# A change to a kernel

A Trainium2 kernel in raw Bass. Each change is traced through the code before it is run; then its result is given, and at the end why.

## The inputs

The reference program's inputs, by name, type and shape:

~~~text
L0_attn_hidden_states: float32 [4, 256, 512]
L0_attn_Wqkv: float32 [512, 544]
L0_attn_Wo: float32 [512, 512]
L0_ffn_qweight_gu: uint32 [64, 2752]
L0_ffn_qzeros_gu: uint32 [4, 344]
L0_ffn_scales_gu: float32 [4, 2752]
L0_ffn_g_idx_gu: int32 [512]
L0_ffn_qweight_down: uint32 [172, 512]
L0_ffn_qzeros_down: uint32 [10, 64]
L0_ffn_scales_down: float32 [10, 512]
L0_ffn_g_idx_down: int32 [1376]
~~~

## The kernel

This version passes the check below. Parts that the changes do not touch are left out, as marked.

~~~python
from contextlib import ExitStack
import numpy as np
import concourse.bass as bass
from concourse import mybir
F32 = mybir.dt.float32
F32R = mybir.dt.float32r
I32 = mybir.dt.int32
U8 = mybir.dt.uint8
BF16 = mybir.dt.bfloat16
ALU = mybir.AluOpType
ACT = mybir.ActivationFunctionType
AX_X = mybir.AxisListType.X
P = 128
EPS = 1e-5
STEP = 32
def alibi_slopes(n):
    cp2 = 2 ** int(np.floor(np.log2(n)))
    base = 2.0 ** (-2.0 ** (-(np.log2(cp2) - 3)))
    return [float(np.float32(v)) for v in base ** np.arange(1, n + 1, dtype=np.float64)]
class Steps:
    def __init__(self, eng, sem, base=0):
        self.eng, self.sem, self.base, self.n = eng, sem, base, 0
    def did(self, ins):
        ins.then_inc(self.sem, 1)
        self.n += 1
    def wait(self):
        self.eng.wait_ge(self.sem, self.base + self.n)
def macaron_block(nc, x_in, w_qkv, w_o, qw_gu, qz_gu, sc_gu, gi_gu, qw_d, qz_d, sc_d, gi_d, out):
    B, S, D = x_in.shape
    T = B * S
    HD = (w_qkv.shape[1] - D) // 2
    NH = D // HD
    F = qw_d.shape[0] * 8
    G_GU, G_D = sc_gu.shape[0], sc_d.shape[0]
    TT = T // P
    KT = D // P
    NJ = (F + P - 1) // P
    HALF = 4 * P
    NHALF = T // HALF
    SEC = (0, 3, 7, NJ)
    SECW = (SEC[1] * P, (SEC[2] - SEC[1]) * P, F - SEC[2] * P)
    NO = NH // 8
    NU = 3 * NO
    NS = NH // 2
    KP_J = SEC[1]
    ROWS1 = list(range(SEC[1], NJ)) + list(range(SEC[1]))
    SLOPES = alibi_slopes(NH)
    WPR = F // 8
    assert (D, HD, S, TT % 4, NHALF) == (512, 16, 2 * P, 0, 2)
    def jw(j):
        return min(P, F - j * P)
    x_tiles = x_in.rearrange("b (t p) d -> (b t) p d", p=P)
    out_tiles = out.rearrange("b (t p) d -> (b t) p d", p=P)
    spill = [None] + [nc.dram_tensor(f"gate_up_part{n}", (P, 2 * KT * 2 * SECW[n]), F32, kind="Internal").ap()
                      for n in (1, 2)]
    spill_d = nc.dram_tensor("down_part", (P, 2 * 2 * D), F32, kind="Internal").ap()
    s_rows = [nc.dram_tensor(f"scale_rows{n}", (G_GU, 2 * w), F32, kind="Internal").ap()
              for n, w in enumerate(SECW)]
    z_rows = [nc.dram_tensor(f"zero_rows{n}", (G_GU, 2 * w // 4), F32, kind="Internal").ap()
              for n, w in enumerate(SECW)]
    q_rows = nc.dram_tensor("q_rows", (B, 2, P, KT * S), F32, kind="Internal").ap()
    slope_rows = nc.dram_tensor("slope_rows", (2, HD, NS * S), F32, kind="Internal").ap()
    d_rows = nc.dram_tensor("down_rows", (G_D, D + D // 4), F32, kind="Internal").ap()
    at = [(nc.sbuf_base + 255) // 256 * 256]
    def place(name, shape, dt, size):
        t = nc.alloc_sbuf_tensor_at(name, shape, dt, offset=at[0])
        n = int(np.prod(shape[1:])) * size
        at[0] += (n + 63) // 64 * 64
        return t
# ... lines 70 to 75 left out
    xn = place("xn", [P, 2, D], F32, 4)
# ... lines 77 to 89 left out
    gneg = place("gneg", [P, KT + NJ], I32, 4)
    stats = place("stats", [P, 4, 6], F32, 4)
    mv = place("mv", [P, TT, 2], F32, 4)
    hot = place("hot", [P, 2], F32, 4)
    rstd = place("rstd", [P, TT], F32, 4)
    nwt = place("nwt", [P, 2, 4], F32, 4)
    dq_at = at[0]
    raw = place("raw", [P, 3, 2 * P], I32, 4)
    raw_d = place("raw_d", [P, 2, D], I32, 4)
    wf = place("wf", [P, 2, D], F32, 4)
    zs = [place(f"zs{n}", [P, KT, 2, w], U8, 1) for n, w in enumerate(SECW)]
    at[0] = max(at[0], dq_at + 4 * (KT * (D + 9 * HD) + KT * D + KT * S))
    ff_at = at[0] = (at[0] + 255) // 256 * 256
# ... lines 103 to 149 left out
    with ctx:
        bank = [ctx.enter_context(nc.psum_tensor(f"bank{n}", [P, 512], F32)) for n in range(6)]
        wide = ctx.enter_context(nc.psum_tensor("bank6_7", [P, 1024], F32))
# ... lines 153 to 155 left out
        def sem(name):
            return ctx.enter_context(nc.semaphore(name))
        x_in_s = [sem(f"x_loaded{n}") for n in range(5)]
        z_in = sem("gate_up_zeros_loaded")
        zd_in = sem("down_zeros_loaded")
# ... lines 161 to 172 left out
        s_ok = [sem(f"scale_rows_in_dram{n}") for n in range(3)]
        z_ok = [sem(f"zero_rows_in_dram{n}") for n in range(3)]
        d_rows_ok = sem("down_rows_in_dram")
        gathered = [sem(f"rows_gathered{n}") for n in range(3)]
        d_gathered = [sem(f"down_rows_gathered{j}") for j in range(NJ)]
        low4_ok = sem("nibble_mask_ready")
        gu_w = sem("gate_up_weight")
        gu_hi = sem("gate_up_hi_ready")
        gu_lo = sem("gate_up_lo_ready")
        d_w = sem("down_weight")
        d_hi = sem("down_hi_ready")
        d_lo = sem("down_lo_ready")
        spilled = sem("tail_spilled")
# ... lines 186 to 189 left out
        xn_ok = sem("xn_ready")
        tr_ok = sem("xn_transposed")
# ... lines 192 to 196 left out
        h_ok = sem("h_done")
        h_hi = sem("h_hi_ready")
        h_lo = sem("h_lo_ready")
        down_ok = sem("down_done")
        sum_ok = sem("token_tile_summed")
        x_upd = sem("x_updated")
        k_base = sem("k_base_ready")
        v_ones = sem("v_ones_set")
        masks_ok = sem("partition_masks_ready")
        tables_ok = sem("mask_tables_ready")
        causal_f = sem("causal_mask_made")
        hot_ok = sem("table_operand_set")
        slopes_set = sem("slopes_set")
# ... lines 210 to 242 left out
        def tile_no(kind, s, t):
            return {"ffn": 4 * s + t + (8 if s >= 2 else 0), "attn": 8 + 2 * s + t}[kind]
        def jt(s, p):
            return ROWS1[p] if s == 1 else p
        def score_units(b, n):
            first = 2 + n if b == 1 else 4 * n // 3
            count = 1 + (n == 8) if b == 1 else 1 + (n % 3 == 2)
            return [] if b >= B or n > 8 else range(first, first + count)
        def ln_bank(b, t):
            return bank[6 + t] if b == 0 else (bank[7 - t] if b == 1 else bank[t])
        def kv_bank(b):
            return bank[6 + b] if b < 2 else bank[0]
        def q_bank(b, h):
            return bank[6 + h] if b == 0 else (bank[7 - h] if b == 1 else bank[1 - h])
        def out_bank(b, t):
            return bank[6 + t] if b == B - 1 else (bank[1 - t] if b == 0 else bank[t])
        def sums_bank(g):
            return bank[2 + g % 2]
        def normed(b):
            return xa if b == B - 1 else at_t[:, b % 2, :, :]
        def section(j):
            n = 0 if j < SEC[1] else (1 if j < SEC[2] else 2)
            return n, slice((j - SEC[n]) * P, (j - SEC[n]) * P + jw(j))
        def w_gu(part, kt, gu, j):
            n, cols = section(j)
            return w_sec[n][:, part, kt, gu, cols]
        def gu_weights(part, j):
            n, cols = section(j)
            return w_sec[n][:, part, :, :, cols]
        def gu_product(j):
            return wide[:, 0:8 * jw(j)].rearrange("p (k g n) -> p k g n", k=KT, g=2)
        def d_weights(part, j):
            return w_d[0:jw(j), j, part, :]
        def tr_bank(s, t):
            return bank[t] if s == 0 else bank[6 + t % 2]
        @block.sync
        def _(sp):
            def load_raw(j):
                if j >= 3:
                    sp.wait_ge(gu_w, j - 2)
                for e in range(2):
                    src = bass.AP(qw_gu.tensor, j * P, [[2 * F, D // 8], [F, 2], [1, jw(j)]])
                    dst = raw[64 * e:64 * e + 64, j % 3, 0:2 * jw(j)].rearrange("p (g n) -> p g n", g=2)
                    sp.dma_start(dst, src).then_inc(raw_in[j % 3], 16)
            def load_raw_d(j):
                if j >= 2:
                    sp.wait_ge(d_w, j - 1)
                src = bass.AP(qw_d.tensor, j * (P // 8) * D, [[D, jw(j) // 8], [0, 8], [1, D]])
                sp.dma_start(raw_d[0:jw(j), j % 2, :], src).then_inc(raw_d_in[j % 2], 16)
            for t in range(4):
                sp.dma_start(x[:, t, :], x_tiles[t]).then_inc(x_in_s[t], 16)
# ... lines 294 to 301 left out
            for n in (1, 2):
                cols = z8[0:2 * G_GU, SEC[n] * P:SEC[n] * P + SECW[n]].bitcast(F32)
                sp.dma_start(z_rows[n].rearrange("r (g n) -> (r g) n", g=2), cols).then_inc(z_ok[n], 16)
            sp.wait_ge(z_bytes[2], 1)
            sp.dma_start(d_rows[:, D:D + D // 4], z8[32:32 + G_D, 0:D].bitcast(F32)).then_inc(d_rows_ok, 16)
            load_raw_d(1)
            for j in range(3, NJ + 1):
                if j < NJ:
                    load_raw(j)
                load_raw_d(j - 1)
                if j == 4:
                    for t in range(4, TT):
                        sp.dma_start(x[:, t, :], x_tiles[t]).then_inc(x_in_s[4], 16)
            sp.wait_ge(d_lo, NJ)
            sp.wait_ge(gu_lo, NJ)
            qkv_rows = w_qkv.rearrange("(k p) n -> p k n", p=P)
            sp.dma_start(wqkv[:, :, 0:D], qkv_rows[:, :, 0:D]).then_inc(aw_in, 16)
            sp.dma_start(wqkv[:, :, D + 8 * HD:D + 9 * HD], qkv_rows[:, :, D + HD:D + 2 * HD])\
                .then_inc(aw_in, 16)
            for c in (0, 2, 3, 4, 6, 7):
                cols = slice(D + c * HD, D + (c + 1) * HD)
                sp.dma_start(wqkv[:, :, cols], qkv_rows[:, :, D:D + HD]).then_inc(aw_in, 16)
            wo_rows = w_o.rearrange("(m o r) n -> m r o n", m=4, o=NO)
            for m in range(4):
# ... lines 326 to 342 left out
            def constant_rows(b):
                dst = qp[b][:, :, :].bitcast(F32).rearrange("p h q -> p (h q)")
                for s in range(2):
                    sp.dma_start(dst[64 * s + 16:64 * s + 32, :], slope_rows[s]).then_inc(q_in[b], 16)
            def q_to_dram(b, h):
                sp.wait_ge(a_qhi, 2 * b + h + 1)
                sp.wait_ge(a_qlo, 2 * b + h + 1)
                for part in range(2):
                    sp.dma_start(q_rows[b, part, :, 2 * h * S:2 * (h + 1) * S],
                                 qst[:, part, 2 * h:2 * h + 2, :].bitcast(F32).rearrange("p m q -> p (m q)"))\
                        .then_inc(q_out[b], 16)
            def q_to_rows(b, h):
                sp.wait_ge(q_out[b], 64 if b == 1 else 32 * (h + 1))
                dst = qp[b][:, :, :].bitcast(F32).rearrange("p (o m) q -> p o (m q)", o=NO)
                for s in range(2):
                    for row0, part in ((0, 0), (32, 1), (48, 0)):
                        src = bass.AP(q_rows.tensor, ((2 * b + part) * P + HD * s) * KT * S + 2 * h * S,
                                      [[KT * S, HD], [2 * HD * KT * S, NO], [1, 2 * S]])
                        rows = dst[64 * s + row0:64 * s + row0 + HD, :, 2 * h * S:2 * (h + 1) * S]
                        sp.dma_start(rows, src).then_inc(q_in[b], 16)
# ... lines 363 to 399 left out
        def _(pool):
# ... lines 401 to 413 left out
            def groups(cols, count):
                g, neg = gidx[:, cols], gneg[:, cols]
                st.did(nc.gpsimd.tensor_scalar(neg, g, 0.0, float(count), ALU.is_lt, ALU.mult))
                st.wait()
                st.did(nc.gpsimd.tensor_tensor(g, neg, g, ALU.add))
                st.wait()
                st.did(nc.gpsimd.tensor_scalar(g, g, float(count - 1), 0.0, ALU.min, ALU.max))
            def group_of(col):
                return bass.IndirectOffsetOnAxis(ap=gidx[:, col:col + 1], axis=0)
            def gather_scales(n, kt):
                s = w_sec[n][:, 0, kt, :, :].rearrange("p g n -> p (g n)").bitcast(F32)
                nc.gpsimd.indirect_dma_start(s, None, s_rows[n], group_of(kt)).then_inc(gathered[n], 16)
            def gather_zeros(n, kt):
                z = zs[n][:, kt, :, :].rearrange("p g n -> p (g n)").bitcast(F32)
                nc.gpsimd.indirect_dma_start(z, None, z_rows[n], group_of(kt)).then_inc(gathered[n], 16)
            def gather_down(j):
                row = bass.IndirectOffsetOnAxis(ap=gidx[0:jw(j), KT + j:KT + j + 1], axis=0)
                dst = w_d[0:jw(j), j, :, :].rearrange("p a n -> p (a n)")[:, 0:D + D // 4].bitcast(F32)
                nc.gpsimd.indirect_dma_start(dst, None, d_rows, row).then_inc(d_gathered[j], 16)
# ... lines 433 to 439 left out
            for kt in range(KT):
                gather_zeros(0, kt)
            pool.wait_ge(gi_d_in, 32)
            groups(slice(KT, KT + NJ), G_D)
            st.wait()
            pool.wait_ge(s_ok[1], 16)
            for kt in range(KT):
                gather_scales(1, kt)
                if kt == 0:
                    pool.wait_ge(z_ok[1], 16)
                gather_zeros(1, kt)
                if kt == 1:
                    pool.wait_ge(d_rows_ok, 32)
                    gather_down(0)
            gather_down(1)
            gather_down(2)
            pool.wait_ge(s_ok[2], 16)
            pool.wait_ge(z_ok[2], 16)
            for kt in range(KT):
                gather_scales(2, kt)
                gather_zeros(2, kt)
            gather_down(3)
            for j in range(4, NJ):
                gather_down(j)
            pool.wait_ge(d_lo, NJ)
            pool.wait_ge(gu_lo, NJ)
            for c in (1, 5):
                nc.gpsimd.memset(wqkv[:, :, D + c * HD:D + (c + 1) * HD], 0.0).then_inc(w_zeros, 1)
            pool.wait_ge(spilled, 32)
            pool.wait_ge(d_spilled, 16)
            pool.wait_ge(down_ok, NJ + 2)
            pool.wait_ge(w_zeros, 2)
            nc.gpsimd.memset(kp[64:128, :, 0, :].bitcast(F32), 0.0).then_inc(k_gaps, 1)
            pool.wait_ge(k_gaps, 1)
            nc.gpsimd.memset(kp[0:64, :, 1, :].bitcast(F32), 0.0).then_inc(k_gaps, 1)
            pool.wait_ge(up_ok, NJ + 4)
            pool.wait_ge(k_gaps, 2)
            pool.wait_ge(slopes_ok, 4)
            nc.gpsimd.tensor_copy(qp_a[:, :, :],
                                  slope_in[:, :].unsqueeze(2).to_broadcast([P, NS, S])).then_inc(slopes_wide, 1)
# ... lines 480 to 484 left out
            nc.gpsimd.affine_select(out=steps[:, :], in_=kconst[:, :], compare_op=ALU.is_ge, fill=0.0, base=-2 * STEP - 1,
                                    pattern=[[-1, S]], channel_multiplier=STEP).then_inc(steps_ok, 1)
            pool.wait_ge(steps_ok, 1)
            st.did(nc.gpsimd.iota(kconst[:, :], [[1, S]], base=-P, channel_multiplier=0,
                                  allow_small_or_imprecise_dtypes=True))
            pool.wait_ge(masks_ok, 3)
            st.wait()
            far = vp[:, :, :, :, :].rearrange("p b t u d -> p (b t u d)")[:, 0:S]
# ... lines 493 to 511 left out
        def _(act):
            gu3 = sc_gu.rearrange("r (g n) -> r g n", g=2)
            def scale_rows(n, cols, src):
                act.dma_start(s_rows[n].rearrange("r (g n) -> r g n", g=2)[:, :, cols], gu3[:, :, src])\
                    .then_inc(s_ok[n], 16)
            act.dma_start(zw[0:2 * G_GU, :], qz_gu.rearrange("r (g w) -> (r g) w", g=2)).then_inc(z_in, 16)
            for e in range(2):
                act.dma_start(graw[64 * e:64 * e + 64, :], gi_gu.rearrange("(r k) -> r k", k=2 * KT))\
                    .then_inc(gi_in, 16)
            scale_rows(0, slice(0, SECW[0]), slice(0, SECW[0]))
            act.dma_start(zw[32:32 + G_D, 0:D // 8], qz_d).then_inc(zd_in, 16)
            whole = F // P
            act.dma_start(gidx[:, KT:KT + whole], gi_d[0:whole * P].rearrange("(j p) -> p j", p=P),
# ... lines 525 to 531 left out
            scale_rows(2, slice(0, SECW[2]), slice(SEC[2] * P, F))
            act.dma_start(d_rows[:, 0:D], sc_d).then_inc(d_rows_ok, 16)
            def xt_high(s, t):
                act.wait_ge(tr_ok, tile_no("ffn", s, t) + 1)
                src = tr_bank(s, t)[:, :].rearrange("p (k n) -> p k n", k=KT)
                nc.scalar.copy(xt[:, 0, :, t * P:(t + 1) * P], src).then_inc(xt_hi, 1)
            def gu_high(j):
                act.wait_ge(gu_w, j + 1)
                nc.scalar.copy(gu_weights(0, j), gu_product(j)).then_inc(gu_hi, 1)
            def d_high(j):
                act.wait_ge(d_w, j + 1)
                nc.scalar.copy(d_weights(0, j), wf[0:jw(j), j % 2, :]).then_inc(d_hi, 1)
            def silu(s, p):
                n = NJ * s + p
                act.wait_ge(gate_ok, n + 1)
                if n >= 2:
                    act.wait_ge(h_ok, n - 1)
                if n == 0:
                    for done in z_ok:
                        act.wait_ge(done, 16)
                    act.wait_ge(d_rows_ok, 32)
                nc.scalar.activation(sil[0:jw(jt(s, p)), n % 2, :], gate_ps[0:jw(jt(s, p)), :], ACT.Silu)\
                    .then_inc(sil_ok, 1)
            def h_high(s, p):
                n = NJ * s + p
                act.wait_ge(h_ok, n + 1)
                if n >= 2:
                    act.wait_ge(down_ok, n - 1)
                nc.scalar.copy(hs[0:jw(jt(s, p)), n % 2, 0, :], hf[0:jw(jt(s, p)), n % 2, :]).then_inc(h_hi, 1)
            def x_copy(b, t):
                act.wait_ge(tr_ok, tile_no("attn", b, t) + 1)
                nc.scalar.copy(xa[:, :, t * P:(t + 1) * P],
                               ln_bank(b, t)[:, :].rearrange("p (k n) -> p k n", k=KT)).then_inc(a_xt, 1)
            def k_high(b):
                act.wait_ge(a_kv, b + 1)
                if b >= 2:
                    act.wait_ge(m_in[b - 2], 64)
                else:
                    act.wait_ge(a_kp, 2 * b)
                nc.scalar.copy(two[:, 0, :], kv_bank(b)[:, 0:S]).then_inc(a_khi, 1)
            def q_high(b, h):
                act.wait_ge(a_q, 2 * b + h + 1)
                if b >= 1 and h == 0:
                    act.wait_ge(q_out[b - 1], 64)
                src = q_bank(b, h)[:, :].rearrange("p (m q) -> p m q", m=2)
                nc.scalar.activation(qst[:, 0, 2 * h:2 * h + 2, :], src, ACT.Copy, scale=HD ** -0.5)\
                    .then_inc(a_qhi, 1)
            def max_high(b):
                act.wait_ge(a_mt, b + 1)
                act.wait_ge(a_kp, 2 * min(b + 2, B))
                nc.scalar.copy(two[0:NH, 0, :], bank[6][0:NH, 0:S]).then_inc(a_mhi, 1)
            def max_to_rows(b):
                act.wait_ge(a_mhi, b + 1)
                act.wait_ge(a_mlo, b + 1)
                act.wait_ge(q_in[b], 16 * 14)
                for s in range(2):
                    for r in range(2):
                        act.dma_start(qp[b][64 * s + 18 + r:64 * s + 19 + r, :, :].bitcast(F32),
                                      two[s:NH:2, r, :].bitcast(F32)).then_inc(m_in[b], 16)
            def exps(b, n):
                o, u = divmod(n, 3)
                g, e = NO * b + o, NU * b + n
                if u < 2 and g >= 2:
                    act.wait_ge(a_near, g - 1)
                if u == 2 and g >= 1:
                    act.wait_ge(a_pv, g)
                for s in range(2):
                    act.wait_ge(a_st, 2 * e + s + 1)
                    dst = pt[o % 2][:, 2 * u:2 * u + 2, s, :] if u < 2 else pt_far[:, :, s, :]
                    src = bank[4 + s][:, :].rearrange("p (h q) -> p h q", h=2 if u < 2 else 4)
                    nc.scalar.activation(dst, src, ACT.Exp).then_inc(a_exp, 1)
            def even_heads(g):
                act.wait_ge(a_pv, g + 1)
                if g >= 1:
                    act.wait_ge(a_norm, g)
                for dst, m in ((num, 4), (den, 5)):
                    nc.scalar.activation(dst[:, :], sums_bank(g)[:, 0:S], ACT.Copy, scale=pmask[:, m:m + 1])\
                        .then_inc(a_even, 1)
            for t in range(4):
                xt_high(0, t)
            act.wait_ge(z_unpacked[1], 8)
            nc.scalar.copy(z8[0:2 * G_GU, SECW[0]:F], zi[0:2 * G_GU, SECW[0]:F]).then_inc(z_bytes[1], 1)
            act.wait_ge(z_unpacked[2], 8)
            nc.scalar.copy(z8[32:32 + G_D, 0:D], zi[32:32 + G_D, 0:D]).then_inc(z_bytes[2], 1)
            gu_high(0)
            gu_high(1)
            for j in range(NJ):
                silu(0, j)
                if j + 2 < NJ:
                    gu_high(j + 2)
                if j + 1 == NJ:
                    d_high(j)
                    xt_high(1, 0)
                    xt_high(1, 1)
                h_high(0, j)
                if j + 1 < NJ:
                    d_high(j)
            for t in range(2, 4):
                xt_high(1, t)
            for j in range(NJ):
                silu(1, j)
                h_high(1, j)
                if j == 2:
                    act.wait_ge(d_lo, NJ)
# ... lines 636 to 694 left out
        def _(dve):
            st = Steps(dve, dve_step)
            def moments(tiles):
                for t in tiles:
                    st.did(nc.vector.bn_stats(stats[:, t % 4, :], x[:, t, :]))
                st.wait()
                for t in tiles:
                    st.did(nc.vector.bn_aggr(mv[:, t, :], stats[:, t % 4, :]))
            def rstd_seed(half):
                a, u, y = nwt[:, 0, :], nwt[:, 1, :], rstd[:, 4 * half:4 * half + 4]
                st.wait()
                st.did(nc.vector.tensor_scalar(a, mv[:, 4 * half:4 * half + 4, 1], EPS, None, ALU.add))
                st.wait()
                st.did(nc.vector.tensor_scalar(u.bitcast(I32), a.bitcast(I32), 1, None,
                                               ALU.logical_shift_right))
                st.wait()
                st.did(nc.vector.tensor_scalar(y.bitcast(I32), u.bitcast(I32), -1.0, float(0x5f3759df),
                                               ALU.mult, ALU.add))
                st.did(nc.vector.tensor_scalar(a, a, -0.5, None, ALU.mult))
            def rstd_step(half):
                a, u, y = nwt[:, 0, :], nwt[:, 1, :], rstd[:, 4 * half:4 * half + 4]
                st.wait()
                st.did(nc.vector.tensor_tensor(u, y, y, ALU.mult))
                st.wait()
                st.did(nc.vector.tensor_tensor(u, u, a, ALU.mult))
                st.wait()
                st.did(nc.vector.scalar_tensor_tensor(out=y, in0=u, scalar=1.5, in1=y, op0=ALU.add,
                                                      op1=ALU.mult))
            def rstds(half):
                rstd_seed(half)
                for _ in range(3):
                    rstd_step(half)
                st.wait()
            def xn_tile(n, tile, spread=False):
                if n >= 2:
                    dve.wait_ge(tr_ok, n - 1)
                dst, src = xn[:, n % 2, :], x[:, tile, :]
                if spread:
                    dst = dst.rearrange("p (k e r) -> p k e r", k=KT, e=2)
                    src = src.rearrange("p (r k e) -> p k e r", k=KT, e=2)
                nc.vector.tensor_scalar(dst, src, mv[:, tile, 0:1],
                                        rstd[:, tile:tile + 1], ALU.subtract, ALU.mult).then_inc(xn_ok, 1)
            def xt_low(s, t):
                dve.wait_ge(xt_hi, 4 * s + t + 1)
                src = tr_bank(s, t)[:, :].rearrange("p (k n) -> p k n", k=KT)
                nc.vector.tensor_tensor(xt[:, 1, :, t * P:(t + 1) * P], src,
                                        xt[:, 0, :, t * P:(t + 1) * P].bitcast(F32), ALU.subtract)\
                    .then_inc(xt_lo, 1)
            def ffn_xn(s, t):
                xn_tile(tile_no("ffn", s, t), 4 * (s % 2) + t, spread=True)
            def gu_weight(j):
                n, cols = section(j)
                dve.wait_ge(raw_in[j % 3], 32 * (j // 3 + 1))
                words = raw[:, j % 3, 0:2 * jw(j)]
                st.did(nc.vector.tensor_scalar(words, words, shifts[:, 0:1], low4[:, :].bitcast(I32),
                                               ALU.logical_shift_right, ALU.bitwise_and))
                dve.wait_ge(gathered[n], 128)
                if j >= 1:
                    dve.wait_ge(gu_lo, j)
                st.wait()
                q = words.bitcast(U8).rearrange("p (g n k) -> p k g n", g=2, k=KT)
                w = gu_product(j)
                st.did(nc.vector.scalar_tensor_tensor(out=w, in0=q, scalar=1.0, in1=zs[n][:, :, :, cols],
                                                      op0=ALU.subtract, op1=ALU.subtract))
                st.wait()
                nc.vector.tensor_tensor(w, w, gu_weights(0, j).bitcast(F32), ALU.mult).then_inc(gu_w, 1)
            def gu_low(j):
                dve.wait_ge(gu_hi, j + 1)
                nc.vector.tensor_tensor(gu_weights(1, j), gu_product(j), gu_weights(0, j).bitcast(F32),
                                        ALU.subtract).then_inc(gu_lo, 1)
            def d_weight(j):
                dve.wait_ge(raw_d_in[j % 2], 16 * (j // 2 + 1))
                words, w = raw_d[0:jw(j), j % 2, :], wf[0:jw(j), j % 2, :]
                st.did(nc.vector.tensor_scalar(words, words, shifts[0:jw(j), 1:2], 15,
                                               ALU.logical_shift_right, ALU.bitwise_and))
                dve.wait_ge(d_gathered[j], 16)
                if j >= 2:
                    dve.wait_ge(d_lo, j - 1)
                st.wait()
                st.did(nc.vector.scalar_tensor_tensor(out=w, in0=words, scalar=1.0,
                                                      in1=d_weights(1, j).bitcast(U8)[:, 0:D],
                                                      op0=ALU.subtract, op1=ALU.subtract))
                st.wait()
                nc.vector.tensor_tensor(w, w, d_weights(0, j).bitcast(F32), ALU.mult).then_inc(d_w, 1)
            def d_low(j):
                dve.wait_ge(d_hi, j + 1)
                nc.vector.tensor_tensor(d_weights(1, j), wf[0:jw(j), j % 2, :], d_weights(0, j).bitcast(F32),
                                        ALU.subtract).then_inc(d_lo, 1)
            def h_mul(s, p):
                n = NJ * s + p
                dve.wait_ge(up_ok, n + 1)
                dve.wait_ge(sil_ok, n + 1)
                if n >= 2:
                    dve.wait_ge(h_hi, n - 1)
                nc.vector.tensor_tensor(hf[0:jw(jt(s, p)), n % 2, :], sil[0:jw(jt(s, p)), n % 2, :],
                                        up_ps[0:jw(jt(s, p)), :], ALU.mult).then_inc(h_ok, 1)
            def h_low(s, p):
                n = NJ * s + p
                dve.wait_ge(h_hi, n + 1)
                nc.vector.tensor_tensor(hs[0:jw(jt(s, p)), n % 2, 1, :], hf[0:jw(jt(s, p)), n % 2, :],
                                        hs[0:jw(jt(s, p)), n % 2, 0, :].bitcast(F32), ALU.subtract)\
                    .then_inc(h_lo, 1)
            def ffn_out(s, tiles=range(4)):
                for t in tiles:
                    dve.wait_ge(*((sum_ok, 3 * s + t + 1) if t < 3 else (down_ok, NJ * (s + 1))))
                    r = x[:, 4 * (s % 2) + t, :]
                    nc.vector.scalar_tensor_tensor(out=r, in0=acc[t][:, :], scalar=0.5, in1=r,
                                                   op0=ALU.mult, op1=ALU.add).then_inc(x_upd, 1)
            dve.wait_ge(pool_step, 1)
            st.did(nc.vector.tensor_scalar(shifts[:, 0:1], pid[:, 0:1], 64, 4, ALU.bitwise_and,
# ... lines 805 to 807 left out
            dve.wait_ge(low4_ok, 1)
            def unpack(n, rows, lo, hi):
                z = zi[rows, 8 * lo:8 * hi].rearrange("p (w e) -> p w e", e=8)
                for e in range(8):
                    nc.vector.tensor_scalar(z[:, :, e], zw[rows, lo:hi], 4 * e, 15,
                                            ALU.logical_shift_right, ALU.bitwise_and)\
                        .then_inc(z_unpacked[n], 1)
            dve.wait_ge(z_in, 16)
            unpack(0, slice(0, 2 * G_GU), 0, SECW[0] // 8)
            dve.wait_ge(z_unpacked[0], 8)
            nc.vector.tensor_copy(z8[0:2 * G_GU, 0:SECW[0]], zi[0:2 * G_GU, 0:SECW[0]]).then_inc(z_bytes[0], 1)
            dve.wait_ge(gi_in, 32)
            for e in range(2):
                rows = slice(64 * e, 64 * e + 64)
                nc.vector.tensor_copy(gidx[rows, 0:KT], graw[rows, e:2 * KT:2]).then_inc(gi_sel, 1)
            for t in range(4):
                dve.wait_ge(x_in_s[t], 16)
                st.did(nc.vector.bn_stats(stats[:, t, :], x[:, t, :]))
            st.wait()
            for t in range(4):
                st.did(nc.vector.bn_aggr(mv[:, t, :], stats[:, t, :]))
            rstds(0)
            ffn_xn(0, 0)
            ffn_xn(0, 1)
            for t in range(4):
                xt_low(0, t)
                if t < 2:
                    ffn_xn(0, t + 2)
            unpack(1, slice(0, 2 * G_GU), SECW[0] // 8, F // 8)
            dve.wait_ge(zd_in, 16)
            unpack(2, slice(32, 32 + G_D), 0, D // 8)
            for j in range(2):
                gu_weight(j)
                gu_low(j)
            for j in range(NJ):
                if j + 1 < NJ:
                    if j + 2 < NJ:
                        gu_weight(j + 2)
                    h_mul(0, j)
                    d_weight(j)
                    if j + 2 < NJ:
                        gu_low(j + 2)
                    h_low(0, j)
                    d_low(j)
                else:
                    d_weight(j)
                    for t in range(2):
                        xt_low(1, t)
                        ffn_xn(1, t + 2)
                    h_mul(0, j)
                    d_low(j)
                    h_low(0, j)
                if NJ - 8 <= j < NJ - 4:
                    if j == NJ - 8:
                        dve.wait_ge(x_in_s[4], 64)
                    moments(range(j - NJ + 12, j - NJ + 13))
                if j == NJ - 4:
                    rstd_seed(1)
                if j in (NJ - 4, NJ - 3):
                    rstd_step(1)
                if j == NJ - 2:
                    rstd_step(1)
                    st.wait()
                    ffn_xn(1, 0)
                    ffn_xn(1, 1)
            for t in range(2, 4):
                xt_low(1, t)
            ffn_out(0)
            def partition_masks():
                block, pair = pid[:, 1:2], pid[:, 2:3]
                st.did(nc.vector.tensor_scalar(block, pid[:, 0:1], 63, 4, ALU.bitwise_and,
# ... lines 879 to 897 left out
            def key_steps():
                row, thr, far = pid[:, 1:2], kmask[:, 0:1], kmask[:, 1:2]
                st.did(nc.vector.tensor_scalar(row, pid[:, 0:1], 63, 0, ALU.bitwise_and, ALU.logical_shift_right))
                st.wait()
                st.did(nc.vector.tensor_copy(thr, row))
                st.wait()
                st.did(nc.vector.tensor_scalar(far, thr, 20.0, -1e30, ALU.is_ge, ALU.mult))
                st.did(nc.vector.tensor_scalar(pmask[:, 7:8], thr, 28.0, None, ALU.is_lt))
                st.wait()
                nc.vector.tensor_tensor(far, far, pmask[:, 7:8], ALU.mult).then_inc(masks_ok, 1)
                nc.vector.tensor_scalar(thr, thr, -19.0 - P / STEP, float(STEP), ALU.add, ALU.mult)\
                    .then_inc(masks_ok, 1)
# ... lines 910 to 927 left out
            def tables():
                dve.wait_ge(consts, 1)
                dve.wait_ge(causal_f, 1)
                nc.vector.tensor_copy(ident_b[:, :], ident[:, :]).then_inc(tables_ok, 1)
                nc.vector.tensor_copy(causal[:, :], above[:, :]).then_inc(tables_ok, 1)
            def maxima(b, k):
                o, u = divmod(k, 3)
                e = NU * b + k
                if k == 0 and b >= 1:
                    dve.wait_ge(a_mt, b)
                for i in range(2):
                    h0, rows = (4 * o + 2 * i, 4) if u == 0 else (4 * o + 2 * u - 2 + i, 2)
                    dve.wait_ge(a_s, 2 * e + i + 1)
                    nc.vector.tensor_reduce(nm[:, min(u, 1), 2 * h0:2 * h0 + rows],
                                            bank[6 + i][:, :].rearrange("p (h n) -> p h n", h=rows),
                                            AX_X, ALU.max, negate=True).then_inc(a_max, 1)
            def max_low(b):
                dve.wait_ge(a_mhi, b + 1)
                nc.vector.tensor_tensor(two[0:NH, 1, :], bank[6][0:NH, 0:S], two[0:NH, 0, :].bitcast(F32),
                                        ALU.subtract).then_inc(a_mlo, 1)
            def q_low(b, h):
                dve.wait_ge(a_qhi, 2 * b + h + 1)
                src = q_bank(b, h)[:, :].rearrange("p (m q) -> p m q", m=2)
                nc.vector.scalar_tensor_tensor(out=qst[:, 1, 2 * h:2 * h + 2, :], in0=src, scalar=HD ** -0.5,
                                               in1=qst[:, 0, 2 * h:2 * h + 2, :].bitcast(F32),
                                               op0=ALU.mult, op1=ALU.subtract).then_inc(a_qlo, 1)
# ... lines 954 to 978 left out
            def odd_heads(g):
                dve.wait_ge(a_even, 2 * g + 2)
                for dst, m in ((num, 5), (den, 4)):
                    nc.vector.scalar_tensor_tensor(out=dst[:, :], in0=sums_bank(g)[:, S:2 * S],
                                                   scalar=pmask[:, m:m + 1], in1=dst[:, :],
                                                   op0=ALU.mult, op1=ALU.add).then_inc(a_odd, 1)
            def normalise(g):
                b, o = divmod(g, NO)
                dve.wait_ge(a_odd, 2 * g + 2)
                st.did(nc.vector.stream_shuffle(den[:, :], den[:, :], [(r + HD) % (2 * HD) for r in range(2 * HD)]))
                st.wait()
                st.did(nc.vector.reciprocal(den[:, :], den[:, :]))
                st.wait()
                if b >= 2:
                    dve.wait_ge(a_y, 2 * (b - 1))
                nc.vector.tensor_tensor(normed(b)[:, o, :], num[:, :], den[:, :], ALU.mult).then_inc(a_norm, 1)
            def attn_out(b, t):
                dve.wait_ge(a_y, 2 * b + t + 1)
                r = x[:, 2 * b + t, :]
                nc.vector.tensor_tensor(r, r, out_bank(b, t)[:, :], ALU.add).then_inc(a_x, 1)
            for j in range(NJ):
                def units(slot):
                    k = 3 * (j - 6) + slot - 2
                    if 0 <= k < NU:
                        maxima(0, k)
# ... lines 1004 to 1121 left out
                h_mul(3, j)
                h_low(3, j)
            ffn_out(3)
        @block.tensor
        def _(pe):
            def transposes(n, ps):
                pe.wait_ge(xn_ok, n + 1)
                for k in range(KT):
                    ins = nc.tensor.transpose(ps[:, k * P:(k + 1) * P], xn[:, n % 2, k * P:(k + 1) * P],
                                              ident[:, :])
                ins.then_inc(tr_ok, 1)
            def ffn_transposes(s, t):
                if s == 1 and t == 0:
                    pe.wait_ge(gu_lo, NJ)
                if s >= 1 and t >= 2:
                    pe.wait_ge(xt_lo, 4 * s + t - 1)
                transposes(tile_no("ffn", s, t), tr_bank(s, t))
            PARTS = ((0, 0), (1, 0), (0, 1))
            def gate_up(s, p, gu):
                n, j = NJ * s + p, jt(s, p)
# ... lines 1142 to 1146 left out
                if s == 2 and p == 0 and gu == 0:
                    pe.wait_ge(a_exp, 2 * NU * B)
                if n >= 1:
                    pe.wait_ge(*((sil_ok, n) if gu == 0 else (h_ok, n)))
                ps = (gate_ps, up_ps)[gu]
                for k in range(KT):
                    if s == 0 and gu == 0 and k == 0:
                        pe.wait_ge(gu_hi, j + 1)
                        pe.wait_ge(gu_lo, j + 1)
                    for q, (a, b) in enumerate(PARTS):
                        ins = nc.tensor.matmul(ps[0:jw(j), :], w_gu(a, k, gu, j), xt[:, b, k, :],
                                               start=(k == 0 and q == 0), stop=(k == KT - 1 and q == 2))
                ins.then_inc((gate_ok, up_ok)[gu], 1)
            def down(s, p):
                n, j = NJ * s + p, jt(s, p)
# ... lines 1162 to 1234 left out
            def max_transposes(b):
                pe.wait_ge(a_max, 2 * NU * (b + 1))
                for t in range(2):
                    ins = nc.tensor.transpose(bank[6][0:NH, t * P:(t + 1) * P], nm[:, t, :], ident[:, :])
                ins.then_inc(a_mt, 1)
# ... lines 1240 to 1269 left out
            def far_values(g):
                b, o = divmod(g, NO)
                pe.wait_ge(a_sel, 3 * g + 3)
                for u in range(2):
                    for i in range(4):
                        ins = nc.tensor.matmul(sums_bank(g)[32 * i:32 * i + 32, u * S + P:(u + 1) * S],
                                               vp[:, b % 3, 1, u, :], pt_far[:, i, u, :],
                                               start=False, stop=True, skip_group_check=True)
                ins.then_inc(a_pv, 1)
            def project_out(b, t, steps):
                pe.wait_ge(a_norm, NO * b + steps[-1] + 1)
                for k in steps:
                    ins = nc.tensor.matmul(out_bank(b, t)[:, :], normed(b)[:, k, t * P:(t + 1) * P],
                                           wo[:, k, :], start=(k == 0), stop=(k == KT - 1))
                if steps[-1] == KT - 1:
                    ins.then_inc(a_y, 1)
# ... lines 1286 to 1336 left out
                def unit(slot):
                    k = 3 * (j - 6) + slot - 2
                    if 0 <= k < NU:
                        scores(0, k)
# ... lines 1341 to 1415 left out
_INS = ["L0_attn_hidden_states", "L0_attn_Wqkv", "L0_attn_Wo", "L0_ffn_qweight_gu", "L0_ffn_qzeros_gu",
        "L0_ffn_scales_gu", "L0_ffn_g_idx_gu", "L0_ffn_qweight_down", "L0_ffn_qzeros_down",
        "L0_ffn_scales_down", "L0_ffn_g_idx_down"]
def kernel(**inputs):
# ... lines 1420 to 1423 left out
    for name in _INS:
# ... lines 1425 to 1428 left out
        args.append(nc.dram_tensor(f"in_{name}", a.shape, mybir.dt.from_np(a.dtype), kind="ExternalInput").ap())
    shape = inputs["L0_attn_hidden_states"].shape
    out = nc.dram_tensor("out", shape, F32, kind="ExternalOutput").ap()
# ... lines 1432 to 1435 left out
~~~

## The check

Each version is built for the chip and then run in the instruction-level simulator with its race detector on. The run must end, and the outputs must be finite and agree with the reference within bounds. A version can fail by a data race, a semaphore race, a deadlock, NaN or inf, wrong values, a read of memory that it has not written, or a refusal by the build. The simulator fills memory that was never written with NaN and refuses most reads of bytes that still belong to an earlier tile.

## Change 1, to the kernel above

~~~diff
--- before.py
+++ after.py
@@ -93,6 +93,7 @@
     hot = place("hot", [P, 2], F32, 4)
     rstd = place("rstd", [P, TT], F32, 4)
     nwt = place("nwt", [P, 2, 4], F32, 4)
+    shift = place("shift", [P, 4], F32, 4)
     dq_at = at[0]
     raw = place("raw", [P, 3, 2 * P], I32, 4)
     raw_d = place("raw_d", [P, 2, D], I32, 4)
@@ -176,6 +177,9 @@
         gathered = [sem(f"rows_gathered{n}") for n in range(3)]
         d_gathered = [sem(f"down_rows_gathered{j}") for j in range(NJ)]
         low4_ok = sem("nibble_mask_ready")
+        first_w = sem("first_gate_up_weight")
+        first_hi = sem("first_gate_up_hi_ready")
+        first_lo = sem("first_gate_up_lo_ready")
         gu_w = sem("gate_up_weight")
         gu_hi = sem("gate_up_hi_ready")
         gu_lo = sem("gate_up_lo_ready")
@@ -200,6 +204,7 @@
         down_ok = sem("down_done")
         sum_ok = sem("token_tile_summed")
         x_upd = sem("x_updated")
+        shift_ok = sem("norm_shift_ready")
         k_base = sem("k_base_ready")
         v_ones = sem("v_ones_set")
         masks_ok = sem("partition_masks_ready")
@@ -271,6 +276,8 @@
             return w_sec[n][:, part, :, :, cols]
         def gu_product(j):
             return wide[:, 0:8 * jw(j)].rearrange("p (k g n) -> p k g n", k=KT, g=2)
+        def first_product(g):
+            return bank[6 + g][:, :].rearrange("p (k n) -> p k n", k=KT)
         def d_weights(part, j):
             return w_d[0:jw(j), j, part, :]
         def tr_bank(s, t):
@@ -278,8 +285,10 @@
         @block.sync
         def _(sp):
             def load_raw(j):
-                if j >= 3:
-                    sp.wait_ge(gu_w, j - 2)
+                if j >= 4:
+                    sp.wait_ge(gu_w, j - 3)
+                elif j == 3:
+                    sp.wait_ge(first_w, 2)
                 for e in range(2):
                     src = bass.AP(qw_gu.tensor, j * P, [[2 * F, D // 8], [F, 2], [1, jw(j)]])
                     dst = raw[64 * e:64 * e + 64, j % 3, 0:2 * jw(j)].rearrange("p (g n) -> p g n", g=2)
@@ -313,7 +322,7 @@
                     for t in range(4, TT):
                         sp.dma_start(x[:, t, :], x_tiles[t]).then_inc(x_in_s[4], 16)
             sp.wait_ge(d_lo, NJ)
-            sp.wait_ge(gu_lo, NJ)
+            sp.wait_ge(gu_lo, NJ - 1)
             qkv_rows = w_qkv.rearrange("(k p) n -> p k n", p=P)
             sp.dma_start(wqkv[:, :, 0:D], qkv_rows[:, :, 0:D]).then_inc(aw_in, 16)
             sp.dma_start(wqkv[:, :, D + 8 * HD:D + 9 * HD], qkv_rows[:, :, D + HD:D + 2 * HD])\
@@ -462,7 +471,7 @@
             for j in range(4, NJ):
                 gather_down(j)
             pool.wait_ge(d_lo, NJ)
-            pool.wait_ge(gu_lo, NJ)
+            pool.wait_ge(gu_lo, NJ - 1)
             for c in (1, 5):
                 nc.gpsimd.memset(wqkv[:, :, D + c * HD:D + (c + 1) * HD], 0.0).then_inc(w_zeros, 1)
             pool.wait_ge(spilled, 32)
@@ -535,8 +544,17 @@
                 act.wait_ge(tr_ok, tile_no("ffn", s, t) + 1)
                 src = tr_bank(s, t)[:, :].rearrange("p (k n) -> p k n", k=KT)
                 nc.scalar.copy(xt[:, 0, :, t * P:(t + 1) * P], src).then_inc(xt_hi, 1)
+            def xn_scaled(s, t):
+                n = tile_no("ffn", s, t)
+                act.wait_ge(shift_ok, s + 1)
+                if n >= 2:
+                    act.wait_ge(tr_ok, n - 1)
+                dst = xn[:, n % 2, :].rearrange("p (k e r) -> p k e r", k=KT, e=2)
+                src = x[:, 4 * s + t, :].rearrange("p (r k e) -> p k e r", k=KT, e=2)
+                nc.scalar.activation(dst, src, ACT.Identity, bias=shift[:, t:t + 1],
+                                     scale=rstd[:, 4 * s + t:4 * s + t + 1]).then_inc(xn_ok, 1)
             def gu_high(j):
-                act.wait_ge(gu_w, j + 1)
+                act.wait_ge(gu_w, j)
                 nc.scalar.copy(gu_weights(0, j), gu_product(j)).then_inc(gu_hi, 1)
             def d_high(j):
                 act.wait_ge(d_w, j + 1)
@@ -607,13 +625,17 @@
                 for dst, m in ((num, 4), (den, 5)):
                     nc.scalar.activation(dst[:, :], sums_bank(g)[:, 0:S], ACT.Copy, scale=pmask[:, m:m + 1])\
                         .then_inc(a_even, 1)
-            for t in range(4):
-                xt_high(0, t)
             act.wait_ge(z_unpacked[1], 8)
             nc.scalar.copy(z8[0:2 * G_GU, SECW[0]:F], zi[0:2 * G_GU, SECW[0]:F]).then_inc(z_bytes[1], 1)
             act.wait_ge(z_unpacked[2], 8)
             nc.scalar.copy(z8[32:32 + G_D, 0:D], zi[32:32 + G_D, 0:D]).then_inc(z_bytes[2], 1)
-            gu_high(0)
+            for t in range(4):
+                xt_high(0, t)
+                if t < 2:
+                    xn_scaled(0, t + 2)
+            for g in range(2):
+                act.wait_ge(first_w, g + 1)
+                nc.scalar.copy(gu_weights(0, 0)[:, :, g, :], first_product(g)).then_inc(first_hi, 1)
             gu_high(1)
             for j in range(NJ):
                 silu(0, j)
@@ -621,11 +643,15 @@
                     gu_high(j + 2)
                 if j + 1 == NJ:
                     d_high(j)
-                    xt_high(1, 0)
-                    xt_high(1, 1)
+                    for t in range(2):
+                        xt_high(1, t)
+                        xn_scaled(1, t + 2)
                 h_high(0, j)
                 if j + 1 < NJ:
                     d_high(j)
+                if j + 2 == NJ:
+                    xn_scaled(1, 0)
+                    xn_scaled(1, 1)
             for t in range(2, 4):
                 xt_high(1, t)
             for j in range(NJ):
@@ -734,6 +760,10 @@
                     src = src.rearrange("p (r k e) -> p k e r", k=KT, e=2)
                 nc.vector.tensor_scalar(dst, src, mv[:, tile, 0:1],
                                         rstd[:, tile:tile + 1], ALU.subtract, ALU.mult).then_inc(xn_ok, 1)
+            def norm_shift(half):
+                nc.vector.scalar_tensor_tensor(out=shift[:, :], in0=mv[:, 4 * half:4 * half + 4, 0], scalar=-1.0,
+                                               in1=rstd[:, 4 * half:4 * half + 4], op0=ALU.mult, op1=ALU.mult)\
+                    .then_inc(shift_ok, 1)
             def xt_low(s, t):
                 dve.wait_ge(xt_hi, 4 * s + t + 1)
                 src = tr_bank(s, t)[:, :].rearrange("p (k n) -> p k n", k=KT)
@@ -742,24 +772,48 @@
                     .then_inc(xt_lo, 1)
             def ffn_xn(s, t):
                 xn_tile(tile_no("ffn", s, t), 4 * (s % 2) + t, spread=True)
-            def gu_weight(j):
-                n, cols = section(j)
+            def gu_words(j):
                 dve.wait_ge(raw_in[j % 3], 32 * (j // 3 + 1))
                 words = raw[:, j % 3, 0:2 * jw(j)]
                 st.did(nc.vector.tensor_scalar(words, words, shifts[:, 0:1], low4[:, :].bitcast(I32),
                                                ALU.logical_shift_right, ALU.bitwise_and))
+                return words.bitcast(U8).rearrange("p (g n k) -> p k g n", g=2, k=KT)
+            def first_weights():
+                q, cols = gu_words(0), slice(0, P)
+                dve.wait_ge(gathered[0], 128)
+                st.wait()
+                def less_zeros(g):
+                    st.did(nc.vector.scalar_tensor_tensor(out=first_product(g), in0=q[:, :, g, :], scalar=1.0,
+                                                          in1=zs[0][:, :, g, cols],
+                                                          op0=ALU.subtract, op1=ALU.subtract))
+                def scaled(g):
+                    st.wait()
+                    nc.vector.tensor_tensor(first_product(g), first_product(g), gu_weights(0, 0)[:, :, g, :].bitcast(F32),
+                                            ALU.mult).then_inc(first_w, 1)
+                def low(g):
+                    dve.wait_ge(first_hi, g + 1)
+                    nc.vector.tensor_tensor(gu_weights(1, 0)[:, :, g, :], first_product(g),
+                                            gu_weights(0, 0)[:, :, g, :].bitcast(F32), ALU.subtract)\
+                        .then_inc(first_lo, 1)
+                less_zeros(0)
+                scaled(0)
+                less_zeros(1)
+                low(0)
+                scaled(1)
+                low(1)
+            def gu_weight(j):
+                n, cols = section(j)
+                q = gu_words(j)
                 dve.wait_ge(gathered[n], 128)
-                if j >= 1:
-                    dve.wait_ge(gu_lo, j)
-                st.wait()
-                q = words.bitcast(U8).rearrange("p (g n k) -> p k g n", g=2, k=KT)
+                dve.wait_ge(*((gu_lo, j - 1) if j >= 2 else (first_lo, 2)))
+                st.wait()
                 w = gu_product(j)
                 st.did(nc.vector.scalar_tensor_tensor(out=w, in0=q, scalar=1.0, in1=zs[n][:, :, :, cols],
                                                       op0=ALU.subtract, op1=ALU.subtract))
                 st.wait()
                 nc.vector.tensor_tensor(w, w, gu_weights(0, j).bitcast(F32), ALU.mult).then_inc(gu_w, 1)
             def gu_low(j):
-                dve.wait_ge(gu_hi, j + 1)
+                dve.wait_ge(gu_hi, j)
                 nc.vector.tensor_tensor(gu_weights(1, j), gu_product(j), gu_weights(0, j).bitcast(F32),
                                         ALU.subtract).then_inc(gu_lo, 1)
             def d_weight(j):
@@ -816,10 +870,13 @@
             unpack(0, slice(0, 2 * G_GU), 0, SECW[0] // 8)
             dve.wait_ge(z_unpacked[0], 8)
             nc.vector.tensor_copy(z8[0:2 * G_GU, 0:SECW[0]], zi[0:2 * G_GU, 0:SECW[0]]).then_inc(z_bytes[0], 1)
+            unpack(1, slice(0, 2 * G_GU), SECW[0] // 8, F // 8)
             dve.wait_ge(gi_in, 32)
             for e in range(2):
                 rows = slice(64 * e, 64 * e + 64)
                 nc.vector.tensor_copy(gidx[rows, 0:KT], graw[rows, e:2 * KT:2]).then_inc(gi_sel, 1)
+            dve.wait_ge(zd_in, 16)
+            unpack(2, slice(32, 32 + G_D), 0, D // 8)
             for t in range(4):
                 dve.wait_ge(x_in_s[t], 16)
                 st.did(nc.vector.bn_stats(stats[:, t, :], x[:, t, :]))
@@ -827,18 +884,14 @@
             for t in range(4):
                 st.did(nc.vector.bn_aggr(mv[:, t, :], stats[:, t, :]))
             rstds(0)
+            norm_shift(0)
             ffn_xn(0, 0)
             ffn_xn(0, 1)
             for t in range(4):
                 xt_low(0, t)
-                if t < 2:
-                    ffn_xn(0, t + 2)
-            unpack(1, slice(0, 2 * G_GU), SECW[0] // 8, F // 8)
-            dve.wait_ge(zd_in, 16)
-            unpack(2, slice(32, 32 + G_D), 0, D // 8)
-            for j in range(2):
-                gu_weight(j)
-                gu_low(j)
+            first_weights()
+            gu_weight(1)
+            gu_low(1)
             for j in range(NJ):
                 if j + 1 < NJ:
                     if j + 2 < NJ:
@@ -853,7 +906,6 @@
                     d_weight(j)
                     for t in range(2):
                         xt_low(1, t)
-                        ffn_xn(1, t + 2)
                     h_mul(0, j)
                     d_low(j)
                     h_low(0, j)
@@ -868,8 +920,8 @@
                 if j == NJ - 2:
                     rstd_step(1)
                     st.wait()
-                    ffn_xn(1, 0)
-                    ffn_xn(1, 1)
+                    dve.wait_ge(xn_ok, 4)
+                    norm_shift(1)
             for t in range(2, 4):
                 xt_low(1, t)
             ffn_out(0)
@@ -1132,7 +1184,7 @@
                 ins.then_inc(tr_ok, 1)
             def ffn_transposes(s, t):
                 if s == 1 and t == 0:
-                    pe.wait_ge(gu_lo, NJ)
+                    pe.wait_ge(gu_lo, NJ - 1)
                 if s >= 1 and t >= 2:
                     pe.wait_ge(xt_lo, 4 * s + t - 1)
                 transposes(tile_no("ffn", s, t), tr_bank(s, t))
@@ -1150,9 +1202,12 @@
                     pe.wait_ge(*((sil_ok, n) if gu == 0 else (h_ok, n)))
                 ps = (gate_ps, up_ps)[gu]
                 for k in range(KT):
-                    if s == 0 and gu == 0 and k == 0:
-                        pe.wait_ge(gu_hi, j + 1)
-                        pe.wait_ge(gu_lo, j + 1)
+                    if s == 0 and j == 0 and k == 0:
+                        pe.wait_ge(first_hi, gu + 1)
+                        pe.wait_ge(first_lo, gu + 1)
+                    if s == 0 and j >= 1 and gu == 0 and k == 0:
+                        pe.wait_ge(gu_hi, j)
+                        pe.wait_ge(gu_lo, j)
                     for q, (a, b) in enumerate(PARTS):
                         ins = nc.tensor.matmul(ps[0:jw(j), :], w_gu(a, k, gu, j), xt[:, b, k, :],
                                                start=(k == 0 and q == 0), stop=(k == KT - 1 and q == 2))
~~~

### Trace

1. Hunks in order.
 - `shift` [P,4] F32 is placed before `dq_at`, 64 bytes per partition.
 - Semaphores `first_w`, `first_hi`, `first_lo` and `shift_ok` are added.
 - `first_product(g)` is a view of `bank[6 + g]`.
 - `load_raw`: j == 3 waits `first_w` 2; j >= 4 waits `gu_w` j-3.
 - SP, Pool and PE waits on `gu_lo` go from NJ to NJ-1.
 - ACT: `xn_scaled` is added (reads x, `shift`, `rstd`; writes `xn`; increments `xn_ok`). `gu_high` waits `gu_w` j. The z8 copies move ahead of `xt_high`. `first_hi` copies are added. `xn_scaled` calls for (0,2), (0,3), (1,0) to (1,3) are added.
 - DVE: `norm_shift`, `gu_words` and `first_weights` are added. `gu_weight` and `gu_low` waits are shifted. Both unpacks move earlier. `ffn_xn(0,2..3)` and `ffn_xn(1,0..3)` are removed. `dve.wait_ge(xn_ok, 4)` is added.
 - PE `gate_up`: j == 0 waits `first_hi`/`first_lo`, later j wait `gu_hi`/`gu_lo` at j.

2. Counts of the shifted semaphores. `gu_w`, `gu_hi` and `gu_lo` now run only for j = 1..NJ-1, so the j-th one brings the count to j and the total is NJ-1. `gu_high(1)` waits `gu_w` 1, `gu_low(1)` waits `gu_hi` 1, and `gate_up` at j = 1 waits 1 and 1. For j = 2, `gu_weight` waits `gu_lo` 1, the last reader of `wide`. The last, j = NJ-1, reaches NJ-1, as the three final waits require. Consistent.

3. Raw slots. j = 3 reuses slot 0. Its last readers are the two `less_zeros` calls, and `scaled(1)` follows a `st.wait()` that covers both before raising `first_w` to 2. j = 4 reuses slot 1 and waits `gu_w` 1, the product of j = 1. Closed.

4. First weight pair. `less_zeros(0)` writes bank 6, and `scaled(0)` waits for it and raises `first_w` to 1. ACT then reads bank 6 and overwrites the gate scales with the high part. DVE meanwhile writes bank 7. `low(0)` waits `first_hi` 1 and reads bank 6. `scaled(1)` waits for `less_zeros(1)`, and ACT's second copy waits `first_w` 2. Could ACT and DVE meet in one bank? Bank 6: `scaled(0)`, ACT, `low(0)` are chained. Bank 7: `less_zeros(1)`, `scaled(1)`, ACT, `low(1)` are chained. The Trainium skill's PSUM page makes two engines in one bank and quadrant a collision, and every such pair here has a semaphore. `gu_weight(1)` writes both banks only after `first_lo` 2. `first_product` assumes `bank[6]` and `bank[7]` are halves of `wide`; that line is left out, but `kv_bank` and `tr_bank` already use those indices.

5. PE at j = 0: gate waits `first_hi`/`first_lo` 1, up waits 2. Each covers its own g columns. Closed.

6. Moved unpacks. `unpack(1)` follows `dve.wait_ge(z_in, 16)`, and `unpack(2)` keeps its `zd_in` wait. They write other columns or rows of `zi` than the z8 copy of section 0 reads. ACT waits 8 on each before its z8 copies. Neither depends on `xt_high`, so moving the copies earlier creates no cycle.

7. `shift` contents. `norm_shift(0)` comes after `rstds(0)`, whose last line is `st.wait()`, so mv and `rstd` are complete. ACT waits `shift_ok` 1. The value is -mean·rstd, and Identity gives rstd·x - mean·rstd, matching the old subtract and multiply. Bias and scale are [P,1] SBUF operands, which the Trainium skill's ScalarE page allows. `norm_shift(1)` overwrites all four columns: have ACT's reads ended? `dve.wait_ge(xn_ok, 4)` needs four increments, and no fifth can exist before `shift_ok` 2. Closed.

8. Second half, deadlock. At j = NJ-2 ACT issues `d_high(NJ-2)`, then waits `shift_ok` 2. DVE's `d_low(NJ-2)` needs only that `d_high`, then reaches `norm_shift(1)`. At j = NJ-1, `xt_high(1,0)` needs `tr_ok` 5 from tile 4, already produced by ACT. `xn_scaled(1,2)` has n = 6 and waits `tr_ok` 5. `xt_high(1,1)` needs `tr_ok` 6 from tile 5, then n = 7 waits 6. DVE's `xt_low(1,0)` and `xt_low(1,1)` follow those high parts, and `h_mul` comes afterwards. No cycle in the printed lines.

9. `xn_ok` now has two producers. Tiles 0 and 1 come from DVE: `ffn_xn(0, 0)`, `ffn_xn(0, 1)`. Tiles 2 to 7 come from ACT. PE's `transposes` waits `pe.wait_ge(xn_ok, n + 1)`. Can an ACT increment stand in for a DVE one?
 - ACT's first increment is `xn_scaled(0, 2)`, issued right after `xt_high(0, 0)`. `xt_high(0, 0)` waits `tr_ok` >= 1. `xn_scaled(0, 2)` waits `shift_ok` >= 1 and, with n = 2, `tr_ok` >= 1.
 - `tr_ok` 1 comes from `transposes(0)`, which waited only `xn_ok` >= 1, that is tile 0.
 - `shift_ok` 1 comes from `norm_shift(0)`, which stands before both `ffn_xn` calls on DVE.
 - The earlier ACT waits on `z_unpacked` refer to still earlier DVE work.
 So nothing ACT has seen includes the completion of `ffn_xn(0, 1)`.

10. Consequence by count. After tile 0, `xn_ok` is 1. The next increment may be DVE's for tile 1 or ACT's for tile 2, each raising it to 2. `transposes(1)` waits `xn_ok` >= 2 and reads `xn[:, 1, :]`, written by DVE. If ACT's arrives first, PE proceeds without tile 1 being complete. In usual timing DVE is well ahead, since ACT's path runs through four transposes and a copy, but no semaphore states that. In the old code all these increments came from the single DVE queue, so counts named tiles.

11. Does the rest of `xn_ok` repeat this? Tile 3 on ACT waits `tr_ok` 2, and tiles 4 to 7 are ACT's own sequence. DVE's tile 8 comes after `xt_low(1, 3)`, which needs `xt_hi` 8 and so `tr_ok` 8. The handover back to DVE is ordered. Only the first handover, tile 1 to tile 2, lacks an edge.

12. Weighing. Weight staging, banks, raw slots, `shift` and the cycle check all close. The fault met first is at `transposes(1)`: the wait `xn_ok` >= 2 can be met by the unordered increments of two engines. The same missing edge also leaves PE's read of `xn` slot 1 unprotected against DVE's write, but its origin is the semaphore count. Values would probably still be right on the simulated timing, so the expected failure is a report from the race detector, as a semaphore race.

Verdict before the run: it fails with a semaphore race (chance of passing: 13 in 100).

### Result

The version failed with a semaphore race.

~~~text
SemaphoreRace: Activation (I-632) increments semaphore 169:xn_ready from 2 to 3 and is not ordered after PE (I-2735)'s wait for it >= 2, which can be met by DVE (I-1460) (incremented it to 2) and also by this update: on hardware the wait may pass after either.
~~~

## Trying a fix

Steps 9 to 12 found this fault: Activation's increment of `xn_ready` from 2 to 3 is tile 2's `xn_scaled(0, 2)`, PE's wait for 2 is `transposes(1)`, and DVE's increment to 2 is `ffn_xn(0, 1)`. ACT must see tile 1 finished before tile 2 counts.

~~~diff
--- before.py
+++ after.py
@@ -548,4 +548,6 @@
                 n = tile_no("ffn", s, t)
                 act.wait_ge(shift_ok, s + 1)
+                if n == 2:
+                    act.wait_ge(xn_ok, 2)
                 if n >= 2:
                     act.wait_ge(tr_ok, n - 1)
~~~

Before tile 2 only DVE raises `xn_ok`, so ACT's wait for 2 names both DVE tiles, and every ACT increment then follows the two that PE's wait counted. Both `ffn_xn` calls precede `xt_low(0, 0)` on DVE and need nothing from ACT, so no cycle arises. No count changes. The later handover to DVE at tile 8 is chained through `tr_ok` and `xt_hi`. The remaining risk is a second fault in left-out lines, such as aliased buffers of the moved unpacks. Chance of passing: 87 in 100.

The patched version passed the check.

The run confirms that the added `act.wait_ge(xn_ok, 2)` clears the report and completes without deadlock; the patched version was not run on a chip. It cures the fault. ACT's tile 2 activation can no longer overlap DVE's tile 1. The same wait could stand in ACT's `for t in range(4):` loop. "need nothing from ACT" is loose: DVE first waits `z_in`, `gi_in` and `zd_in`, and ACT issues DMAs behind them, earlier in its stream.

## Why change 1 failed

The rule is in the message: an increment that a wait did not count must not be able to satisfy that wait in place of one that it counted. An increment outside the count is safe once it is ordered after the wait, or after the increments that the wait counted; ACT's first one was ordered after neither.

In the passing kernel all these increments came from DVE in order, so counts named tiles.

The overview page says engines synchronise only through semaphores, so a chip could let PE read `xn[:, 1, :]` before DVE finished tile 1. That order looks unlikely in timing and was not run.

The trace in hindsight. Steps 9 and 10 decided it and hold. Step 4 rested in part on the left-out binding of `bank[6]` and `bank[7]`. The patched version keeps the weight staging, the raw-slot waits and the `shift` reuse of steps 2 to 7, and the ACT/DVE order of step 8, so those doubts close for the simulator. The unprotected `xn` read that step 12 adds is the same missing edge, and the patched version supplies it.

To carry over. When part of a producer's work moves to another engine but keeps incrementing the same counting semaphore, check for each wait value that every increment outside its count, from either engine, is ordered after the wait or after the increments that the wait counted.
